# A change to a kernel

A Trainium2 kernel in raw Bass. Each change is traced through the code before it is run; then its result is given, and at the end why.

## The inputs

From the reference program:

~~~python
kernel_name = 'mk_gnn_preln_d2_gnn_r16_192b42'
~~~

The reference program's inputs, by name, type and shape:

~~~text
x: float32 [3125, 256]
src: int32 [100000]
dst: int32 [100000]
edge_attr_64: float32 [100000, 64]
edge_type_16: int32 [100000]
L0_gnn_W1: float32 [320, 256]
L0_gnn_b1: float32 [256]
L0_gnn_W2: float32 [256, 256]
L0_gnn_b2: float32 [256]
L0_gnn_Wg: float32 [320, 256]
L0_gnn_bg: float32 [256]
L0_gnn_gamma: float32 [256]
L0_gnn_beta: float32 [256]
L1_gnn_Wf: float32 [16, 256, 256]
L1_gnn_Wb: float32 [16, 256, 256]
L1_gnn_loop_weight: float32 [256, 256]
L1_gnn_forward_bias: float32 [256]
L1_gnn_backward_bias: float32 [256]
L1_gnn_self_bias: float32 [256]
~~~

## The kernel

This version passes the check below. Parts that the changes do not touch are left out, as marked.

~~~python
import concourse.bass as bass
from concourse import mybir
from contextlib import ExitStack
F32 = mybir.dt.float32
F32R = mybir.dt.float32r
I32 = mybir.dt.int32
ALU = mybir.AluOpType
ACT = mybir.ActivationFunctionType
AX = mybir.AxisListType
RMAX = bass.bass_isa.ReduceOp.max
P = 128
NODES, H, DE, RELS = 3125, 256, 64, 16
EDGES = 100000
NB = -(-NODES // P)
NPAD = NB * P
LAST = NODES - (NB - 1) * P
J = 4
SE = J * P
ST = -(-EDGES // SE)
COLS = ST * J
HK = H // P
AW = H + 2
NQ = RELS
EPS = 1e-5
NW = 15
OB = 6
SI = COLS // 8
S1 = 12
T1 = 2 * SI + NQ // 2 + 1
S2 = SI // 4 + 1
T2 = T1 + 2 * SI + 4
RG = 4
RI = P // RG
RR = COLS // RG
RP = ST // RG
GS = 4
QS = 24
assert ST == GS + QS * NQ // 2 and QS % GS == 0 and QS == NB - 1
assert ST % 2 == 0 and NQ % 2 == 0 and NB % 5 == 0 and (NB - 1) % OB == 0
assert ST % GS == 0 and COLS % RG == 0 and ST % RG == 0 and SI == S1 * (NQ // 2) + 2 == 2 * (S2 + QS)
def gnn_program(nc, x, dst_l, src_l, typ_l, ea_t, W1, b1, W2, b2, Wg, bg, gamma, beta,
                Wrel, Wl, fbias, bbias, sbias, out):
    ptab = nc.dram_tensor("ptab", (NPAD, 2 * H), F32, kind="Internal").ap()
    proj = [nc.dram_tensor(f"proj{d}", (RELS * NPAD, H), F32, kind="Internal").ap() for d in range(2)]
    sorted1 = nc.dram_tensor("sorted1", (P, COLS), F32, kind="Internal").ap()
    sorted2 = nc.dram_tensor("sorted2", (P, COLS), F32, kind="Internal").ap()
    ctx = ExitStack()
    with ctx:
        def sb(name, shape, dt=F32):
            return ctx.enter_context(nc.sbuf_tensor(name, shape, dt))
        def pb(name, shape):
            return ctx.enter_context(nc.psum_tensor(name, shape, F32))
        def sem(name):
            return ctx.enter_context(nc.semaphore(name))
# ... lines 55 to 78 left out
        dst_f = sb("dst_f", [P, COLS])
        src_f = sb("src_f", [P, COLS])
        row_src = sb("row_src", [P, COLS], I32)
# ... lines 82 to 84 left out
        row_dst = sb("row_dst", [P, COLS], I32)
# ... lines 86 to 88 left out
        gslot = sb("gslot", [P, GS, J], I32)
# ... lines 90 to 116 left out
        hT = hr[:, 0:12800].rearrange("p (c k n) -> p c k n", c=2, k=HK)
        wsp = hr[:, 12800:16896].rearrange("p (a c k f) -> p a c k f", a=2, c=2, k=HK)
        slot_iota, slot_base = srt[:, 0:P].bitcast(I32), srt[:, P:P + NB].bitcast(I32)
        onehot2 = [t.rearrange("p (a j n) -> p a j n", j=J, n=P) for t in (fa[:, 8192:8192 + GS * SE], fa[:, 4224:4224 + 3 * SE])]
        PARTS = ((1, 0), (0, 1), (0, 0))
# ... lines 122 to 125 left out
        pslots = [pu[:, 0, :], pu[:, 1, :], pg[:, 0:2, :].rearrange("p j f -> p (j f)"),
                  pg[:, 2:4, :].rearrange("p j f -> p (j f)"), pc[:, 0:2, :].rearrange("p j f -> p (j f)")]
# ... lines 128 to 151 left out
        s_wlo = sem("s_wlo")
# ... lines 153 to 165 left out
        s_in1 = sem("s_in1")
        s_out2 = sem("s_out2")
        s_plan = sem("s_plan")
        s_rows = sem("s_rows")
        s_gath = [[sem(f"s_gath{k}_{h}") for h in range(GS if k else 2)] for k in range(3)]
        s_back = sem("s_back")
        s_ea = [sem(f"s_ea{k}") for k in range(2)]
# ... lines 173 to 187 left out
        s_sagg = sem("s_sagg")
        s_sadd = sem("s_sadd")
        s_done = [None] + [sem(f"s_done{k}") for k in (1, 2)]
        s_rows2 = sem("s_rows2")
        s_xagg = [sem(f"s_xagg{k}") for k in range(3)]
        s_self = sem("s_self")
        s_selfadd = sem("s_selfadd")
# ... lines 195 to 197 left out
        s_pev = [sem(f"s_pev{k}") for k in range(5)]
        s_pst = [sem(f"s_pst{k}") for k in range(5)]
# ... lines 200 to 203 left out
        block = ctx.enter_context(nc.Block())
        def past(s, n):
            return not isinstance(s, int) or s >= n
        def evacuate(eng, copy, q, b):
            n = b % 5
            eng.wait_ge(s_proj, NB * q + b + 1)
            if b >= 5:
                eng.wait_ge(s_pst[n], 16 * (5 * q + b // 5))
            elif past(q, 1):
                eng.wait_ge(s_pst[n], 16 * 5 * q)
            copy(pstage[n].rearrange("p r f -> p (r f)"), pslots[n]).then_inc(s_pev[n], 1)
        def supertiles(eng):
            yield 0, 0, 0
            yield 1, 1, 0
            with eng.Fori(0, ST // 2 - 1) as i:
                yield 2 * i + 2, 0, i + 1
                yield 2 * i + 3, 1, i + 1
        def windows_of(eng, k, s, n):
            _, words = nc.values_load_multi_w_load_instructions(
                win[k][0:1, bass.ds(s, n)], engines=(eng.engine,), min_val=0, max_val=(1 << 24) - 1,
                skip_runtime_bounds_check_because="the program packs them")
            return [(bounded(eng, w & 31), bounded(eng, (w >> 5) & 31), (w >> 10) & 0x3FFF) for w in words]
        def bounded(eng, v):
            return eng.snap(nc.s_assert_within(v, 0, NB - 1, skip_runtime_bounds_check_because="they are blocks' numbers"))
        def quads(eng):
            for n in range(GS):
                yield n, n, 0
            with eng.Fori(1, ST // GS) as i:
                for n in range(GS):
                    yield GS * i + n, n, i
        @block.sync
        def _(sp):
            for t, a in ((dst_i, dst_l), (src_t, src_l), (typ_i, typ_l)):
                sp.dma_start(t[:, :], a).then_inc(s_idx, 16)
# ... lines 238 to 256 left out
            for s, par, pair in supertiles(sp):
                if past(s, 2):
                    sp.wait_ge(s_eal, s - 1)
                for h in range(2):
                    sp.dma_start(ea[h * DE:(h + 1) * DE, par, :],
                                 ea_t[bass.ds(s, 1), :, :].rearrange("o d e -> (o d) e")).then_inc(s_ea[par], 16)
            wv = Wrel.rearrange("(q r) (k p) f -> q p k r f", r=2, p=P)
            pv = [proj[d].rearrange("(q r b p) f -> q p b r f", r=2, b=NB, p=P) for d in range(2)]
            def load_weights(q, par):
                for kk in range(HK):
                    sp.dma_start(wraw[:, par, kk, :, :],
                                 wv[bass.ds(q, 1), :, kk, :, :].rearrange("q p r f -> (q p) r f")).then_inc(s_wrel[par], 16)
            def store_projections(q, d):
                for b in range(NB):
                    n = b % 5
                    sp.wait_ge(s_pev[n], 5 * q + b // 5 + 1)
                    sp.dma_start(pv[d][bass.ds(q - d * (NQ // 2), 1), :, b, :, :].rearrange("q p r f -> (q p) r f"),
                                 pstage[n]).then_inc(s_pst[n], 16)
            def relations(i, d, last=False):
                for u in range(2):
                    q = 2 * i + u
                    store_projections(q, d)
                    if not last:
                        sp.wait_ge(s_wlo, q + 1)
                        load_weights(q + 2, u)
            sp.wait_ge(s_core, ST)
# ... lines 283 to 291 left out
            for g in range(RG):
                sp.dma_start(key[g * RI:(g + 1) * RI, :].rearrange("i (k r) -> i k r", r=RR),
                             sorted1.rearrange("(k i) (g r) -> g i k r", i=RI, r=RR)[g]).then_inc(s_in1, 16)
            with sp.Fori(NQ // 4, NQ // 4 + 2) as i:
                relations(i, 1)
            sp.wait_ge(s_sort, T2)
            sp.dma_start(sorted2, srt[:, :]).then_inc(s_out2, 16)
            sp.wait_ge(s_out2, 16)
# ... lines 300 to 304 left out
                relations(i, 1)
            relations(NQ // 2 - 1, 1, last=True)
            for n in range(5):
                sp.wait_ge(s_pst[n], 16 * 5 * NQ)
            for b in range(0, NB - 1, OB):
                sp.wait_ge(s_final, b + OB)
                sp.dma_start(out[b * P:(b + OB) * P, :].rearrange("(b p) f -> p b f", p=P), res[:, b:b + OB, :]).then_inc(s_out, 16)
# ... lines 312 to 315 left out
        def _(pool):
            nc.gpsimd.iota(slot_iota, pattern=[[1, P]], base=0, channel_multiplier=0)
            nc.gpsimd.iota(slot_base, pattern=[[P, NB]], base=0, channel_multiplier=0)
            nc.gpsimd.memset(ident[:, :], 0.0)
            nc.gpsimd.memset(ones_row[:, :], 1.0).then_inc(s_pool, 1)
            pool.wait_ge(s_pool, 1)
            nc.gpsimd.affine_select(out=ident[:, :], in_=ident[:, :], compare_op=ALU.not_equal, fill=1.0,
                                    base=0, pattern=[[-1, P]], channel_multiplier=1).then_inc(s_memset, 1)
            def reduce_windows(k):
                pool.wait_ge(s_wmm[k], 1)
                nc.gpsimd.partition_all_reduce(wall[k].rearrange("p a s -> p (a s)"),
                                               wred.rearrange("p a s -> p (a s)"), P, RMAX).then_inc(s_wall[k], 1)
            for k in range(3):
                for c, more in ((s_xoh[k], 0), (s_xagg[k], 0), (s_xadd[k], 1)):
                    pool.sem_inc(c, NB + more)
            reduce_windows(0)
            for k in range(2):
                pool.wait_ge(s_tabst[k], 16 * ((NB + 1 - k) // 2))
            pool.wait_ge(s_ready, 1)
            for s, n, rnd in quads(pool):
                if past(s, 2):
                    pool.wait_ge(s_u, s - 1)
                    pool.wait_ge(s_gsum, s - 1)
                pool.wait_ge(s_plan, GS // 2 * rnd + n // 2 + 1)
                pool.sem_inc(s_go, 1)
                for j in range(J):
                    pool.indirect_dma_start(pbuf[:, n % 2, j, :], None, ptab[:, :],
                                            bass.IndirectOffsetOnAxis(ap=slot[:, n, j:j + 1], axis=0)
                                            ).then_inc(s_gath[0][n % 2], 16)
            pool.wait_ge(s_zero[0], 1)
            for k in (1, 2):
                if k == 2:
                    reduce_windows(1)
                for n in range(5):
                    pool.wait_ge(s_pst[n], 16 * 5 * (NQ // 2) * k)
                for s, n, rnd in quads(pool):
                    if past(s, GS):
                        pool.wait_ge(s_done[k], s - GS + 1)
                    elif k == 2:
                        pool.wait_ge(s_done[1], ST)
                    pool.wait_ge(s_rows if k == 1 else s_rows2, GS // 2 * rnd + n // 2 + 1)
                    pool.sem_inc(s_go, 1)
                    for j in range(J):
                        pool.indirect_dma_start(gbuf[:, n, j, 0:H], None, proj[k - 1][:, :],
                                                bass.IndirectOffsetOnAxis(ap=gslot[:, n, j:j + 1], axis=0)
                                                ).then_inc(s_gath[k][n], 16)
        @block.scalar
        def _(act):
            def sqrt_var(k):
                act.wait_ge(s_var[k], 1)
                nc.scalar.activation(rstd[:, :], mv[:, :, 1], ACT.Sqrt, bias=eps_t[:, 0:1]).then_inc(s_std[k], 1)
            def normalise(k, b, src, func):
                if b == 0:
                    act.wait_ge(s_norm[k], 1)
                nc.scalar.activation(acc[:, b, 0:H], src[:, b, 0:H], func, bias=nmr[:, b:b + 1],
                                     scale=rstd[:, b:b + 1]).then_inc(s_h[k], 1)
# ... lines 372 to 379 left out
            def features_high(s, par, pair):
                act.wait_ge(s_ea[par], 32 * (pair + 1))
                if past(s, 2):
                    act.wait_ge(s_u, s - 1)
                    act.wait_ge(s_g, s - 1)
                nc.scalar.copy(eas[:, par, :], ea[:, par, :]).then_inc(s_eah, 1)
            def relu_high(s, par):
                act.wait_ge(s_u, s + 1)
                if past(s, 2):
                    act.wait_ge(s_core, s - 1)
                for k in range(HK):
                    last = nc.scalar.activation(uT[:, par, 0, k, :], pu[:, k, :], ACT.Relu)
                last.then_inc(s_relu, 1)
            def gates(s, par):
                act.wait_ge(s_gsum, s + 1)
                nc.scalar.activation(gate[:, par, :, :], gate[:, par, :, :], ACT.Sigmoid).then_inc(s_gate, 1)
            def messages_high(s, par):
                act.wait_ge(s_msg, s + 1)
                if past(s, 2):
                    act.wait_ge(s_add[0], s - 1)
                nc.scalar.copy(msg[:, par, 0, :, :], gate[:, par, :, :]).then_inc(s_mhi, 1)
            def take_plan(s, n):
                nc.scalar.copy(slot[:, n:n + 2, :].rearrange("p a c -> p (a c)"),
                               src_t[:, bass.ds(J * s, 2 * J)]).then_inc(s_plan, 1)
# ... lines 404 to 427 left out
            def transposed_high(b):
                act.wait_ge(s_tr[1], b + 1)
                nc.scalar.copy(hT[:, 0, :, b * P:(b + 1) * P],
                               pa[:, b % 2, 0:H].rearrange("p (k n) -> p k n", k=HK)).then_inc(s_hhi, 1)
            for b in range(NB):
                normalise(2, b, res, ACT.Relu)
                if b >= 1:
                    transposed_high(b - 1)
            transposed_high(NB - 1)
            def relations(i, next_i, every=False):
                for u in range(2):
                    if next_i is True or u == 0:
                        weights_high(2 * i + u + 1, 1 - u, i + u)
                    for b in range(NB):
                        if every or b % 5 % 2 == 0:
                            evacuate(act, nc.scalar.copy, 2 * i + u, b)
            def weights_high(q, par, half):
                act.wait_ge(s_wrel[par], 16 * HK * (half + 1))
                if past(q, 2):
                    act.wait_ge(s_proj, NB * (q - 1))
                nc.scalar.copy(wsp[:, par, 0, :, :].rearrange("p k f -> p (k f)"),
                               wraw[:, par, :, :, :].rearrange("p k r f -> p (k r f)")).then_inc(s_whi, 1)
            weights_high(0, 0, 0)
            relations(0, True, every=True)
            with act.Fori(1, NQ // 4) as i:
                relations(i, True, every=True)
            with act.Fori(NQ // 4, NQ // 2 - 1) as i:
                relations(i, True)
            relations(NQ // 2 - 1, False)
            def take_rows2(s, n, rnd):
                for h in (n, n + 1):
                    if past(rnd, 1):
                        act.wait_ge(s_gath[2][h], 16 * J * rnd)
                    else:
                        act.wait_ge(s_gath[1][h], 16 * J * (ST // GS))
                nc.scalar.copy(gslot[:, n:n + 2, :].rearrange("p a j -> p (a j)"),
                               row_dst[:, bass.ds(J * s, 2 * J)]).then_inc(s_rows2, 1)
            act.wait_ge(s_wmm[1], 1)
            for n in range(0, GS, 2):
                take_rows2(n, n, 0)
            for b in range(NB):
                act.wait_ge(s_mean, b + 1)
                nc.scalar.copy(acc[:, b, :], iota[:, 0:1].to_broadcast([P, AW])).then_inc(s_zero[1], 1)
            with act.Fori(1, ST // GS) as i:
                for n in range(0, GS, 2):
                    take_rows2(GS * i + n, n, i)
        @block.tensor
        def _(pe):
            def transposes(k, b):
                pe.wait_ge(s_h[2 * k], b + 1)
                if b >= 2:
                    pe.wait_ge(s_hT[k], b - 1)
                for kk in range(HK):
                    last = nc.tensor.transpose(pa[:, b % 2, kk * P:(kk + 1) * P], acc[:, b, kk * P:(kk + 1) * P], ident[:, :])
                last.then_inc(s_tr[k], 1)
            def table(b):
                pe.wait_ge(s_hT[0], b + 1)
                if b >= 2:
                    pe.wait_ge(s_tabc, b - 1)
                for kk in range(HK):
                    nc.tensor.matmul(pu[:, b % 2, :], hTt[:, b % 2, kk, :], wtop[:, kk, :], start=(kk == 0), stop=False)
                nc.tensor.matmul(pu[:, b % 2, :], ones_row[:, :], brow[:, :], start=False, stop=True).then_inc(s_tab, 1)
            def own(b):
                pe.wait_ge(s_hT[1], b + 1)
                if b >= 2:
                    pe.wait_ge(s_selfadd, b - 1)
                for n, (a, c) in enumerate(PARTS):
                    for kk in range(HK):
                        last = nc.tensor.matmul(pu[:, b % 2, 0:H], hT[:, a, kk, b * P:(b + 1) * P], w2s[:, c, kk, :],
                                                start=(n == kk == 0), stop=(n == 2 and kk == HK - 1))
                last.then_inc(s_self, 1)
# ... lines 499 to 562 left out
            def sum_messages(s, par, w):
                sum_edges(0, s, par, [msg[:, par, c, :, :] for c in (1, 0)], (s_mlo, s + 1), H, w)
            def sum_messages_further(par, w):
                sum_further(0, par, [msg[:, par, c, :, :] for c in (1, 0)], H, w)
            def sum_projections(k, s, n, rnd, w):
                sum_edges(k, s, n % 2, [gbuf[:, n, :, :]], (s_gath[k][n], 16 * J * (rnd + 1)), AW, w)
                sum_further(k, n % 2, [gbuf[:, n, :, :]], AW, w)
            def sum_backward(s, n, rnd, w):
                lo, hi, wx = w
                def products2(out, at):
                    for j in range(J):
                        last = nc.tensor.matmul(out[:, 0:AW], onehot2[at // GS][:, at % GS, j, :], gbuf[:, n, j, :],
                                                start=(j == 0), stop=(j == J - 1))
                    return last
# ... lines 577 to 614 left out
                    transposes(1, b + 1)
                own(b)
            pe.wait_ge(s_selfadd, NB)
            def project(q, u, b, d):
                n = b % 5
                if b >= 5 or past(q, 1):
                    pe.wait_ge(s_pev[n], 5 * q + b // 5)
                if d:
                    nc.tensor.matmul(pslots[n].rearrange("p (r f) -> p r f", r=2), ones_k[:, :],
                                     bias_k[:, 1:2, :].to_broadcast([P, 2, H]), start=True, stop=False)
                for m, (a, c) in enumerate(PARTS):
                    for kk in range(HK):
                        last = nc.tensor.matmul(pslots[n], hT[:, a, kk, b * P:(b + 1) * P], wsp[:, u, c, kk, :],
                                                start=(not d and m == 0 and kk == 0), stop=(m == 2 and kk == HK - 1))
                last.then_inc(s_proj, 1)
            def forward_relations(i):
                for u in range(2):
                    pe.wait_ge(s_wlo, 2 * i + u + 1)
                    for b in range(NB):
                        project(2 * i + u, u, b, 0)
            forward_relations(0)
            with pe.Fori(1, NQ // 4) as i:
                forward_relations(i)
            for n, w in enumerate(windows_of(pe, 0, 0, GS)):
                sum_projections(1, n, n, 0, w)
            with pe.Fori(0, NQ // 4) as i:
                for u in range(2):
                    q = 2 * i + NQ // 2 + u
                    pe.wait_ge(s_wlo, q + 1)
                    project(q, u, 0, 1)
                    for m in range(QS):
                        project(q, u, m + 1, 1)
                        t = QS * u + m
                        if m % GS == 0:
                            w = windows_of(pe, 0, 2 * QS * i + GS + t, GS)
                        sum_projections(1, 2 * QS * i + GS + t, m % GS, 2 * QS // GS * i + 1 + t // GS, w[m % GS])
            pe.wait_ge(s_add[1], ST)
            pe.wait_ge(s_win[1], 1)
            for s, n, rnd in quads(pe):
# ... lines 654 to 657 left out
        def _(dve):
            n_link = [0]
            def link(ins):
                n_link[0] += 1
                ins.then_inc(s_dve, 1)
                dve.wait_ge(s_dve, n_link[0])
# ... lines 664 to 685 left out
            def add_own(b):
                dve.wait_ge(s_self, b + 1)
                last = nc.vector.scalar_tensor_tensor(out=res[:, b, :], in0=pu[:, b % 2, 0:H], scalar=2.0,
                                                      in1=res[:, b, :], op0=ALU.mult, op1=ALU.add)
                last.then_inc(s_selfadd, 1)
            def window_extremes(k, blk):
                v = blk.rearrange("p (s j) -> p s j", j=J)
                nc.vector.tensor_reduce(wred[:, 0, :], v, AX.X, ALU.max)
                link(nc.vector.tensor_reduce(wred[:, 1, :], v, AX.X, ALU.min))
                nc.vector.tensor_scalar(wred[:, 1, :], wred[:, 1, :], -1.0, None, ALU.mult).then_inc(s_wmm[k], 1)
# ... lines 696 to 731 left out
            def split(parts, raw):
                link(nc.vector.tensor_copy(parts[0], raw))
                nc.vector.tensor_tensor(parts[1], raw, parts[0], ALU.subtract)
            def split_row(parts, raw):
                link(nc.vector.tensor_copy(parts, raw))
                link(nc.vector.tensor_tensor(raw, raw, parts, ALU.subtract))
                link(nc.vector.tensor_scalar(parts, parts, ident[0:2, 0:1], None, ALU.mult))
                link(nc.vector.scalar_tensor_tensor(out=parts, in0=raw, scalar=ident[0:2, 1:2], in1=parts,
                                                    op0=ALU.mult, op1=ALU.add))
# ... lines 741 to 753 left out
            def add_gathered(s, par, pair):
                dve.wait_ge(s_g, s + 1)
                dve.wait_ge(s_gath[0][par], 16 * J * (pair + 1))
                if past(s, 2):
                    dve.wait_ge(s_mlo, s - 1)
                nc.vector.tensor_tensor(gate[:, par, :, :], pg[:, :, :], pbuf[:, par, :, H:2 * H], ALU.add).then_inc(s_gsum, 1)
            def features_low(s, par):
                dve.wait_ge(s_eah, s + 1)
                low = slice(DE, 2 * DE)
                nc.vector.tensor_tensor(eas[low, par, :], ea[low, par, :], eas[low, par, :], ALU.subtract).then_inc(s_eal, 1)
            def relu_low(s, par):
                dve.wait_ge(s_relu, s + 1)
                nc.vector.scalar_tensor_tensor(out=uT[:, par, 1, :, :], in0=pu[:, :, :], scalar=0.0, in1=uT[:, par, 0, :, :],
                                               op0=ALU.max, op1=ALU.subtract).then_inc(s_ulo, 1)
            def one_hot(k, s, par, keys, w):
                lo, hi, wx = w
                if past(s, 2):
                    dve.wait_ge(s_agg[k], s - 1)
                compare(k, par, lo, s, keys).then_inc(s_oh[k], 1)
            def compare(k, at, b, s, keys):
                nodes = (iota_p if k else iota[:, :]).unsqueeze(1).to_broadcast([P, J, P])
                own_keys = keys[:, bass.ds(J * s, J)].unsqueeze(2).to_broadcast([P, J, P])
                return nc.vector.scalar_tensor_tensor(out=(onehot0, onehot, onehot2[at // GS])[k][:, at % GS, :, :], in0=nodes, scalar=base[:, bass.ds(b, 1)],
                                                      in1=own_keys, op0=ALU.add, op1=ALU.is_equal)
            def messages(s, par):
                dve.wait_ge(s_core, s + 1)
                dve.wait_ge(s_gate, s + 1)
                nc.vector.tensor_tensor(gate[:, par, :, :], gate[:, par, :, :], pc[:, :, :], ALU.mult).then_inc(s_msg, 1)
            def messages_low(s, par):
                dve.wait_ge(s_mhi, s + 1)
                if past(s, 2):
                    dve.wait_ge(s_add[0], s - 1)
                nc.vector.tensor_tensor(msg[:, par, 1, :, :], gate[:, par, :, :], msg[:, par, 0, :, :],
                                        ALU.subtract).then_inc(s_mlo, 1)
            def add_sums(k, s, par, keys, width, w):
                lo, hi, wx = w
                def add_block(b):
                    dve.wait_ge(s_add[k], s + 1)
                    dve.wait_ge(s_xadd[k], wx + b)
                    dve.wait_ge(s_xagg[k], wx + b)
                    t = acc[:, bass.ds(b, 1), 0:width].rearrange("p o f -> p (o f)")
                    nc.vector.tensor_tensor(t, t, pa[:, 1 - par, 0:width], ALU.add).then_inc(s_xadd[k], 1)
                with dve.If(hi > lo):
                    compare(k, 2, bounded(dve, lo + 1), s, keys).then_inc(s_xoh[k], 1)
                dve.wait_ge(s_xadd[k], wx + lo + 1)
                if past(s, 1):
                    dve.wait_ge(s_add[k], s)
                dve.wait_ge(s_agg[k], s + 1)
                t = acc[:, bass.ds(lo, 1), 0:width].rearrange("p o f -> p (o f)")
                nc.vector.tensor_tensor(t, t, pa[:, par, 0:width], ALU.add).then_inc(s_add[k], 1)
                with dve.If(hi > lo):
                    with dve.If(hi > lo + 1):
                        with dve.Fori(lo + 2, hi + 1) as b:
                            add_block(b - 1)
                            compare(k, 2, b, s, keys).then_inc(s_xoh[k], 1)
                    add_block(hi)
                dve.sem_inc(s_done[k], 1)
            def compare2(s, n, w):
                lo, hi, wx = w
                if past(s, GS):
                    dve.wait_ge(s_agg[2], s - GS + 1)
                compare(2, n, lo, s, src_f).then_inc(s_oh[2], 1)
                if past(s, 2):
                    dve.wait_ge(s_sagg, s - 1)
                compare(2, GS + n % 2, bounded(dve, lo + 1), s, src_f).then_inc(s_soh, 1)
            def add2(s, n, w):
                lo, hi, wx = w
                def add(b, sums):
                    t = acc[:, bass.ds(b, 1), :].rearrange("p o f -> p (o f)")
                    return nc.vector.tensor_tensor(t, t, sums[:, 0:AW], ALU.add)
                dve.wait_ge(s_xadd[2], wx + lo + 2)
                if past(s, 1):
                    dve.wait_ge(s_sadd, s)
                dve.wait_ge(s_agg[2], s + 1)
                add(lo, first_sums[n]).then_inc(s_add[2], 1)
                dve.wait_ge(s_add[2], s + 1)
                dve.wait_ge(s_sagg, s + 1)
                add(bounded(dve, lo + 1), second_sums[n % 2]).then_inc(s_sadd, 1)
                with dve.If(hi > lo + 1):
                    with dve.Fori(lo + 2, hi + 1) as b:
                        dve.wait_ge(s_xadd[2], wx + b)
                        compare(2, GS + 2, b, s, src_f).then_inc(s_xoh[2], 1)
                        dve.wait_ge(s_sadd, s + 1)
                        dve.wait_ge(s_xagg[2], wx + b)
                        add(b, further_sums).then_inc(s_xadd[2], 1)
                dve.sem_inc(s_done[2], 1)
# ... lines 840 to 851 left out
                def add_block(b):
                    dve.wait_ge(s_add[0], s + 1)
                    dve.wait_ge(s_xadd[0], wx + b)
                    dve.wait_ge(s_xagg[0], wx + b)
                    t = acc[:, bass.ds(b, 1), 0:H].rearrange("p o f -> p (o f)")
                    nc.vector.tensor_tensor(t, t, pa[:, 1 - par, 0:H], ALU.add).then_inc(s_xadd[0], 1)
# ... lines 858 to 924 left out
            def weights_low(q, par):
                dve.wait_ge(s_whi, q + 1)
                nc.vector.tensor_tensor(wsp[:, par, 1, :, :].rearrange("p k f -> p (k f)"),
                                        wraw[:, par, :, :, :].rearrange("p k r f -> p (k r f)"),
                                        wsp[:, par, 0, :, :].rearrange("p k f -> p (k f)"), ALU.subtract).then_inc(s_wlo, 1)
            def sort_step(before, c):
                if not isinstance(before, int) or before > 0:
                    dve.wait_ge(s_sort, before)
                    dve.sem_inc(s_step, 1)
                top = tops[:, 8 * c:8 * c + 8]
                nc.vector.max(out=top, in_=key[:, :]).then_inc(s_sort, 1)
                dve.wait_ge(s_sort, before + 1)
                dve.sem_inc(s_step, 1)
                nc.vector.match_replace(out=key[:, :], in_to_replace=top, in_values=key[:, :], imm_value=0.0).then_inc(s_sort, 1)
            def keep_sorted(before, it, n):
                if not isinstance(it, int):
                    it = dve.snap(nc.s_assert_within(it, 0, SI - n, skip_runtime_bounds_check_because="the callers see to it"))
                dve.wait_ge(s_sort, before)
                nc.vector.tensor_copy(srt[:, bass.ds(8 * it, 8 * n)], tops[:, 0:8 * n]).then_inc(s_sort, 1)
            def forward_relations(i):
                for u in range(2):
                    weights_low(2 * i + u + 1, 1 - u)
                    before = (2 * S1 + 1) * (2 * i + u)
                    for n in range(S1):
                        sort_step(before + 2 * n, n)
                    keep_sorted(before + 2 * S1, S1 * (2 * i + u), S1)
            def sort_rest():
                rest = SI - S1 * (NQ // 2)
                before = T1 - 2 * rest - 1
                for n in range(rest):
                    sort_step(before + 2 * n, n)
                keep_sorted(before + 2 * rest, SI - rest, rest)
            def sort_region(i, u, half):
                before = T1 + (SI + 2) * i + (2 * S2 + 1) * u
                steps = S2 - u
                if u == half == 0:
                    dve.wait_ge(s_in1, 16 * RG)
                for c in range(2 * half, steps if half == QS // 2 - 1 else 2 * half + 2):
                    sort_step(before + 2 * c, c)
                if half == QS // 2 - 1:
                    keep_sorted(before + 2 * steps, SI // 2 * i + S2 * u, steps)
            weights_low(0, 0)
            forward_relations(0)
            with dve.Fori(1, NQ // 4) as i:
                forward_relations(i)
            sort_rest()
            def take_rows(k, s, n):
                table = row_src[:, :] if k == 1 else row_dst[:, :]
                if not isinstance(s, int):
                    s = dve.snap(nc.s_assert_within(s, 0, ST - 2, skip_runtime_bounds_check_because="an If sees to the last"))
                nc.vector.tensor_copy(gslot[:, n:n + 2, :].rearrange("p a j -> p (a j)"),
                                      table[:, bass.ds(J * s, 2 * J)]).then_inc(s_rows, 1)
            def order_by_source():
                dve.wait_ge(s_back, 16 * RG * (P // RI))
                key_i, blk_i = key[:, :].bitcast(I32), src_blk.bitcast(I32)
                link(nc.vector.tensor_scalar(row_dst[:, :], key_i, 16, 4095, ALU.logical_shift_right, ALU.bitwise_and))
                link(nc.vector.tensor_copy(src_f[:, :], row_dst[:, :]))
                link(nc.vector.tensor_scalar(blk_i, key_i, 23, 31, ALU.logical_shift_right, ALU.bitwise_and))
                link(nc.vector.tensor_copy(src_blk, blk_i))
                link(nc.vector.tensor_scalar(row_dst[:, :], key_i, 65535, None, ALU.bitwise_and))
                window_extremes(1, src_blk)
# ... lines 986 to 993 left out
                for b in range(NB):
                    nc.vector.scalar_tensor_tensor(out=res[:, b, :], in0=acc[:, b, 0:H], scalar=inv[:, b:b + 1],
                                                   in1=res[:, b, :], op0=ALU.mult, op1=ALU.add).then_inc(done, 1)
            take_rows(1, 0, 0)
            take_rows(1, 2, 2)
            w = windows_of(dve, 0, 0, GS)
            one_hot(1, 0, 0, dst_f, w[0])
            for n in range(1, GS):
                one_hot(1, n, n % 2, dst_f, w[n])
                add_sums(1, n - 1, 1 - n % 2, dst_f, AW, w[n - 1])
                if n == 2:
                    take_rows(1, GS, 0)
            with dve.Fori(0, NQ // 4) as i:
                with dve.If(i > NQ // 4 - 2):
                    order_by_source()
                for u in range(2):
                    q = 2 * i + NQ // 2 + u
                    for m in range(QS):
                        s = 2 * QS * i + GS + QS * u + m
                        if m % GS == 0:
                            w = windows_of(dve, 0, s - 1, GS + 1)
                        if m % 2 == 1:
                            with dve.If(i < 2):
                                sort_region(i, u, m // 2)
                        one_hot(1, s, m % 2, dst_f, w[m % GS + 1])
                        add_sums(1, s - 1, 1 - m % 2, dst_f, AW, w[m % GS])
                        if m % 2 == 0 and not (u == 1 and m == QS - 2):
                            take_rows(1, s + 2, (m + 2) % GS)
                        elif m % 2 == 0:
                            with dve.If(i < NQ // 4 - 1):
                                take_rows(1, s + 2, (m + 2) % GS)
                        if (m + 1) % 5 % 2 == 1:
                            evacuate(dve, nc.vector.tensor_copy, q, m + 1)
                        if m == 1 and u == 0:
                            weights_low(q + 1, 1)
                        elif m == 1:
                            with dve.If(i < NQ // 4 - 1):
                                weights_low(q + 1, 0)
            w = windows_of(dve, 0, ST - 1, 1)[0]
            add_sums(1, ST - 1, 1, dst_f, AW, w)
            dve.wait_ge(s_xadd[1], w[2] + w[1] + 1)
# ... lines 1035 to 1039 left out
            dve.wait_ge(s_zero[1], NB)
            def backward_quad(i, last=False):
                w = windows_of(dve, 1, GS * i, GS + (0 if last else 2))
                for n in range(GS):
                    if n + 2 < len(w):
                        compare2(GS * i + n + 2, (n + 2) % GS, w[n + 2])
                    add2(GS * i + n, n, w[n])
                return w
            for n in range(5):
                dve.wait_ge(s_pst[n], 16 * 5 * NQ)
            for n, w in enumerate(windows_of(dve, 1, 0, 2)):
                compare2(n, n, w)
            backward_quad(0)
            with dve.Fori(1, ST // GS - 1) as i:
                backward_quad(i)
            w = backward_quad(ST // GS - 1, last=True)[-1]
            dve.wait_ge(s_xadd[2], w[2] + w[1] + 1)
            dve.wait_ge(s_sadd, ST)
            mean(2, s_final)
_INS = ['x', 'dst_l', 'src_l', 'typ_l', 'ea_t', 'W1', 'b1', 'W2', 'b2', 'Wg', 'bg', 'gamma', 'beta',
        'Wrel', 'Wl', 'fbias', 'bbias', 'sbias']
def kernel(**inputs):
# ... lines 1062 to 1064 left out
    def order(a, fill):
        a = np.asarray(a)
        full = np.full((ST * SE,) + a.shape[1:], fill, a.dtype)
        full[:EDGES] = a
        return full.reshape((ST, P, J) + a.shape[1:])
# ... lines 1070 to 1083 left out
    for name in _INS:
        a = np.ascontiguousarray(named[name])
        arrays["in_" + name] = a
        args.append(nc.dram_tensor("in_" + name, a.shape, mybir.dt.from_np(a.dtype), kind="ExternalInput").ap())
    args.append(nc.dram_tensor("out_0", (NODES, H), F32, kind="ExternalOutput").ap())
# ... lines 1089 to 1092 left out
~~~

## The check

Each version is built for the chip and then run in the instruction-level simulator with its race detector on. The run must end, and the outputs must be finite and agree with the reference within bounds. A version can fail by a data race, a semaphore race, a deadlock, NaN or inf, wrong values, a read of memory that it has not written, or a refusal by the build. The simulator fills memory that was never written with NaN and refuses most reads of bytes that still belong to an earlier tile.

## Change 1, to the kernel above

~~~diff
--- before.py
+++ after.py
@@ -28,13 +28,14 @@
 S1 = 12
 T1 = 2 * SI + NQ // 2 + 1
 S2 = SI // 4 + 1
-T2 = T1 + 2 * SI + 4
 RG = 4
 RI = P // RG
 RR = COLS // RG
 RP = ST // RG
 GS = 4
 QS = 24
+QQ = QS // GS
+T2 = T1 + (2 * GS + 1) * QQ * (NQ // 4) + 5
 assert ST == GS + QS * NQ // 2 and QS % GS == 0 and QS == NB - 1
 assert ST % 2 == 0 and NQ % 2 == 0 and NB % 5 == 0 and (NB - 1) % OB == 0
 assert ST % GS == 0 and COLS % RG == 0 and ST % RG == 0 and SI == S1 * (NQ // 2) + 2 == 2 * (S2 + QS)
@@ -166,7 +167,7 @@
         s_in1 = sem("s_in1")
         s_out2 = sem("s_out2")
         s_plan = sem("s_plan")
-        s_rows = sem("s_rows")
+        s_rows = [None] + [sem(f"s_rows{k}") for k in (1, 2)]
         s_gath = [[sem(f"s_gath{k}_{h}") for h in range(GS if k else 2)] for k in range(3)]
         s_back = sem("s_back")
         s_ea = [sem(f"s_ea{k}") for k in range(2)]
@@ -188,7 +189,6 @@
         s_sagg = sem("s_sagg")
         s_sadd = sem("s_sadd")
         s_done = [None] + [sem(f"s_done{k}") for k in (1, 2)]
-        s_rows2 = sem("s_rows2")
         s_xagg = [sem(f"s_xagg{k}") for k in range(3)]
         s_self = sem("s_self")
         s_selfadd = sem("s_selfadd")
@@ -204,13 +204,18 @@
         block = ctx.enter_context(nc.Block())
         def past(s, n):
             return not isinstance(s, int) or s >= n
-        def evacuate(eng, copy, q, b):
-            n = b % 5
+        def loop(eng, first, end):
+            eng.addr_align(256)
+            return eng.Fori(first, end)
+        def place(q, b):
+            return (GS, q) if b == 0 else ((b - 1) % GS, QQ * q + (b - 1) // GS)
+        def quad_place(q, r, n):
+            return n, QQ * q + r
+        def evacuate(eng, copy, q, b, at):
+            n, use = at
             eng.wait_ge(s_proj, NB * q + b + 1)
-            if b >= 5:
-                eng.wait_ge(s_pst[n], 16 * (5 * q + b // 5))
-            elif past(q, 1):
-                eng.wait_ge(s_pst[n], 16 * 5 * q)
+            if past(use, 1):
+                eng.wait_ge(s_pst[n], 16 * use)
             copy(pstage[n].rearrange("p r f -> p (r f)"), pslots[n]).then_inc(s_pev[n], 1)
         def supertiles(eng):
             yield 0, 0, 0
@@ -223,6 +228,9 @@
                 win[k][0:1, bass.ds(s, n)], engines=(eng.engine,), min_val=0, max_val=(1 << 24) - 1,
                 skip_runtime_bounds_check_because="the program packs them")
             return [(bounded(eng, w & 31), bounded(eng, (w >> 5) & 31), (w >> 10) & 0x3FFF) for w in words]
+        def bounded_to(eng, v, most):
+            return v if isinstance(v, int) else eng.snap(nc.s_assert_within(
+                v, 0, most, skip_runtime_bounds_check_because="an If sees to the last"))
         def bounded(eng, v):
             return eng.snap(nc.s_assert_within(v, 0, NB - 1, skip_runtime_bounds_check_because="they are blocks' numbers"))
         def quads(eng):
@@ -231,6 +239,9 @@
             with eng.Fori(1, ST // GS) as i:
                 for n in range(GS):
                     yield GS * i + n, n, i
+        def forward_quads(eng, i, u):
+            with loop(eng, 0, QQ) as r:
+                yield r, GS + 2 * QS * i + QS * u + GS * r, 2 * QQ * i + QQ * u + r + 1
         @block.sync
         def _(sp):
             for t, a in ((dst_i, dst_l), (src_t, src_l), (typ_i, typ_l)):
@@ -268,8 +279,8 @@
                                  wv[bass.ds(q, 1), :, kk, :, :].rearrange("q p r f -> (q p) r f")).then_inc(s_wrel[par], 16)
             def store_projections(q, d):
                 for b in range(NB):
-                    n = b % 5
-                    sp.wait_ge(s_pev[n], 5 * q + b // 5 + 1)
+                    n, use = place(q, b)
+                    sp.wait_ge(s_pev[n], use + 1)
                     sp.dma_start(pv[d][bass.ds(q - d * (NQ // 2), 1), :, b, :, :].rearrange("q p r f -> (q p) r f"),
                                  pstage[n]).then_inc(s_pst[n], 16)
             def relations(i, d, last=False):
@@ -305,7 +316,7 @@
                 relations(i, 1)
             relations(NQ // 2 - 1, 1, last=True)
             for n in range(5):
-                sp.wait_ge(s_pst[n], 16 * 5 * NQ)
+                sp.wait_ge(s_pst[n], 16 * NQ * (1 if n == GS else QQ))
             for b in range(0, NB - 1, OB):
                 sp.wait_ge(s_final, b + OB)
                 sp.dma_start(out[b * P:(b + OB) * P, :].rearrange("(b p) f -> p b f", p=P), res[:, b:b + OB, :]).then_inc(s_out, 16)
@@ -347,13 +358,13 @@
                 if k == 2:
                     reduce_windows(1)
                 for n in range(5):
-                    pool.wait_ge(s_pst[n], 16 * 5 * (NQ // 2) * k)
+                    pool.wait_ge(s_pst[n], 16 * (NQ // 2) * k * (1 if n == GS else QQ))
                 for s, n, rnd in quads(pool):
                     if past(s, GS):
                         pool.wait_ge(s_done[k], s - GS + 1)
                     elif k == 2:
                         pool.wait_ge(s_done[1], ST)
-                    pool.wait_ge(s_rows if k == 1 else s_rows2, GS // 2 * rnd + n // 2 + 1)
+                    pool.wait_ge(s_rows[k], GS // 2 * rnd + n // 2 + 1)
                     pool.sem_inc(s_go, 1)
                     for j in range(J):
                         pool.indirect_dma_start(gbuf[:, n, j, 0:H], None, proj[k - 1][:, :],
@@ -434,13 +445,33 @@
                 if b >= 1:
                     transposed_high(b - 1)
             transposed_high(NB - 1)
-            def relations(i, next_i, every=False):
+            def take_rows(k, s, n, rnd):
+                for h in (n, n + 1):
+                    if past(rnd, 1):
+                        act.wait_ge(s_gath[k][h], 16 * J * rnd)
+                    elif k == 2:
+                        act.wait_ge(s_gath[1][h], 16 * J * (ST // GS))
+                nc.scalar.copy(gslot[:, n:n + 2, :].rearrange("p a j -> p (a j)"),
+                               (row_src if k == 1 else row_dst)[:, bass.ds(J * s, 2 * J)]).then_inc(s_rows[k], 1)
+            def forward_relations(i):
                 for u in range(2):
-                    if next_i is True or u == 0:
-                        weights_high(2 * i + u + 1, 1 - u, i + u)
+                    weights_high(2 * i + u + 1, 1 - u, i + u)
                     for b in range(NB):
-                        if every or b % 5 % 2 == 0:
-                            evacuate(act, nc.scalar.copy, 2 * i + u, b)
+                        evacuate(act, nc.scalar.copy, 2 * i + u, b, place(2 * i + u, b))
+            def backward_relations(i, last=False):
+                for u in range(2):
+                    q = 2 * i + NQ // 2 + u
+                    if not (last and u):
+                        weights_high(q + 1, 1 - u, i + NQ // 4 + u)
+                    evacuate(act, nc.scalar.copy, q, 0, place(q, 0))
+                    for r, s, t in forward_quads(act, i, u):
+                        for n in range(GS):
+                            evacuate(act, nc.scalar.copy, q, GS * r + 1 + n, quad_place(q, r, n))
+                            if n % 2 == 1 and not (last and u):
+                                take_rows(1, s + GS + n - 1, n - 1, t + 1)
+                            elif n % 2 == 1:
+                                with act.If(r < QQ - 1):
+                                    take_rows(1, bounded_to(act, s + GS + n - 1, ST - 2), n - 1, t + 1)
             def weights_high(q, par, half):
                 act.wait_ge(s_wrel[par], 16 * HK * (half + 1))
                 if past(q, 2):
@@ -448,29 +479,24 @@
                 nc.scalar.copy(wsp[:, par, 0, :, :].rearrange("p k f -> p (k f)"),
                                wraw[:, par, :, :, :].rearrange("p k r f -> p (k r f)")).then_inc(s_whi, 1)
             weights_high(0, 0, 0)
-            relations(0, True, every=True)
-            with act.Fori(1, NQ // 4) as i:
-                relations(i, True, every=True)
-            with act.Fori(NQ // 4, NQ // 2 - 1) as i:
-                relations(i, True)
-            relations(NQ // 2 - 1, False)
-            def take_rows2(s, n, rnd):
-                for h in (n, n + 1):
-                    if past(rnd, 1):
-                        act.wait_ge(s_gath[2][h], 16 * J * rnd)
-                    else:
-                        act.wait_ge(s_gath[1][h], 16 * J * (ST // GS))
-                nc.scalar.copy(gslot[:, n:n + 2, :].rearrange("p a j -> p (a j)"),
-                               row_dst[:, bass.ds(J * s, 2 * J)]).then_inc(s_rows2, 1)
+            forward_relations(0)
+            with loop(act, 1, NQ // 4) as i:
+                forward_relations(i)
+            for t in range(2):
+                for n in range(0, GS, 2):
+                    take_rows(1, GS * t + n, n, t)
+            with act.Fori(0, NQ // 4 - 1) as i:
+                backward_relations(i)
+            backward_relations(NQ // 4 - 1, last=True)
             act.wait_ge(s_wmm[1], 1)
             for n in range(0, GS, 2):
-                take_rows2(n, n, 0)
+                take_rows(2, n, n, 0)
             for b in range(NB):
                 act.wait_ge(s_mean, b + 1)
                 nc.scalar.copy(acc[:, b, :], iota[:, 0:1].to_broadcast([P, AW])).then_inc(s_zero[1], 1)
-            with act.Fori(1, ST // GS) as i:
+            with loop(act, 1, ST // GS) as i:
                 for n in range(0, GS, 2):
-                    take_rows2(GS * i + n, n, i)
+                    take_rows(2, GS * i + n, n, i)
         @block.tensor
         def _(pe):
             def transposes(k, b):
@@ -615,39 +641,39 @@
                     transposes(1, b + 1)
                 own(b)
             pe.wait_ge(s_selfadd, NB)
-            def project(q, u, b, d):
-                n = b % 5
-                if b >= 5 or past(q, 1):
-                    pe.wait_ge(s_pev[n], 5 * q + b // 5)
+            def project(q, u, b, at, d):
+                n, use = at
+                w = wsp[:, u, :, :, :] if isinstance(u, int) else wsp[:, bass.ds(u, 1), :, :, :].rearrange("p o c k f -> p (o c) k f")
+                if past(use, 1):
+                    pe.wait_ge(s_pev[n], use)
                 if d:
                     nc.tensor.matmul(pslots[n].rearrange("p (r f) -> p r f", r=2), ones_k[:, :],
                                      bias_k[:, 1:2, :].to_broadcast([P, 2, H]), start=True, stop=False)
                 for m, (a, c) in enumerate(PARTS):
                     for kk in range(HK):
-                        last = nc.tensor.matmul(pslots[n], hT[:, a, kk, b * P:(b + 1) * P], wsp[:, u, c, kk, :],
+                        last = nc.tensor.matmul(pslots[n], hT[:, a, kk, b * P:(b + 1) * P], w[:, c, kk, :],
                                                 start=(not d and m == 0 and kk == 0), stop=(m == 2 and kk == HK - 1))
                 last.then_inc(s_proj, 1)
             def forward_relations(i):
                 for u in range(2):
                     pe.wait_ge(s_wlo, 2 * i + u + 1)
                     for b in range(NB):
-                        project(2 * i + u, u, b, 0)
+                        project(2 * i + u, u, b, place(2 * i + u, b), 0)
             forward_relations(0)
             with pe.Fori(1, NQ // 4) as i:
                 forward_relations(i)
             for n, w in enumerate(windows_of(pe, 0, 0, GS)):
                 sum_projections(1, n, n, 0, w)
-            with pe.Fori(0, NQ // 4) as i:
-                for u in range(2):
-                    q = 2 * i + NQ // 2 + u
-                    pe.wait_ge(s_wlo, q + 1)
-                    project(q, u, 0, 1)
-                    for m in range(QS):
-                        project(q, u, m + 1, 1)
-                        t = QS * u + m
-                        if m % GS == 0:
-                            w = windows_of(pe, 0, 2 * QS * i + GS + t, GS)
-                        sum_projections(1, 2 * QS * i + GS + t, m % GS, 2 * QS // GS * i + 1 + t // GS, w[m % GS])
+            with loop(pe, 0, NQ // 2) as i:
+                q = i + NQ // 2
+                pe.wait_ge(s_wlo, q + 1)
+                u = pe.snap(nc.s_assert_within(q & 1, 0, 1))
+                project(q, u, 0, place(q, 0), 1)
+                for m in range(QS):
+                    project(q, u, m + 1, place(q, m + 1), 1)
+                    if m % GS == 0:
+                        w = windows_of(pe, 0, QS * i + GS + m, GS)
+                    sum_projections(1, QS * i + GS + m, m % GS, QQ * i + 1 + m // GS, w[m % GS])
             pe.wait_ge(s_add[1], ST)
             pe.wait_ge(s_win[1], 1)
             for s, n, rnd in quads(pe):
@@ -954,26 +980,16 @@
                 for n in range(rest):
                     sort_step(before + 2 * n, n)
                 keep_sorted(before + 2 * rest, SI - rest, rest)
-            def sort_region(i, u, half):
-                before = T1 + (SI + 2) * i + (2 * S2 + 1) * u
-                steps = S2 - u
-                if u == half == 0:
-                    dve.wait_ge(s_in1, 16 * RG)
-                for c in range(2 * half, steps if half == QS // 2 - 1 else 2 * half + 2):
-                    sort_step(before + 2 * c, c)
-                if half == QS // 2 - 1:
-                    keep_sorted(before + 2 * steps, SI // 2 * i + S2 * u, steps)
+            def sort_second(quads_before, c, last=False):
+                before = T1 + (2 * GS + 1) * quads_before + 2 * c
+                sort_step(before, c)
+                if last:
+                    keep_sorted(before + 2, GS * quads_before, c + 1)
             weights_low(0, 0)
             forward_relations(0)
-            with dve.Fori(1, NQ // 4) as i:
+            with loop(dve, 1, NQ // 4) as i:
                 forward_relations(i)
             sort_rest()
-            def take_rows(k, s, n):
-                table = row_src[:, :] if k == 1 else row_dst[:, :]
-                if not isinstance(s, int):
-                    s = dve.snap(nc.s_assert_within(s, 0, ST - 2, skip_runtime_bounds_check_because="an If sees to the last"))
-                nc.vector.tensor_copy(gslot[:, n:n + 2, :].rearrange("p a j -> p (a j)"),
-                                      table[:, bass.ds(J * s, 2 * J)]).then_inc(s_rows, 1)
             def order_by_source():
                 dve.wait_ge(s_back, 16 * RG * (P // RI))
                 key_i, blk_i = key[:, :].bitcast(I32), src_blk.bitcast(I32)
@@ -994,41 +1010,32 @@
                 for b in range(NB):
                     nc.vector.scalar_tensor_tensor(out=res[:, b, :], in0=acc[:, b, 0:H], scalar=inv[:, b:b + 1],
                                                    in1=res[:, b, :], op0=ALU.mult, op1=ALU.add).then_inc(done, 1)
-            take_rows(1, 0, 0)
-            take_rows(1, 2, 2)
             w = windows_of(dve, 0, 0, GS)
             one_hot(1, 0, 0, dst_f, w[0])
             for n in range(1, GS):
                 one_hot(1, n, n % 2, dst_f, w[n])
                 add_sums(1, n - 1, 1 - n % 2, dst_f, AW, w[n - 1])
-                if n == 2:
-                    take_rows(1, GS, 0)
-            with dve.Fori(0, NQ // 4) as i:
-                with dve.If(i > NQ // 4 - 2):
+            def forward_sums(i, u, sorting=False, last=False):
+                if not last:
+                    weights_low(2 * i + NQ // 2 + u + 1, 1 - u)
+                for r, s, t in forward_quads(dve, i, u):
+                    w = windows_of(dve, 0, s - 1, GS + 1)
+                    for n in range(GS):
+                        one_hot(1, s + n, n % 2, dst_f, w[n + 1])
+                        add_sums(1, s + n - 1, 1 - n % 2, dst_f, AW, w[n])
+                        if sorting:
+                            sort_second(2 * QQ * i + QQ * u + r, n, last=(n == GS - 1))
+            dve.wait_ge(s_in1, 16 * RG)
+            with dve.Fori(0, NQ // 8) as i:
+                for u in range(2):
+                    forward_sums(i, u, sorting=True)
+            for c in range(2):
+                sort_second(QQ * (NQ // 4), c, last=(c == 1))
+            for i in range(NQ // 8, NQ // 4):
+                if i == NQ // 4 - 1:
                     order_by_source()
                 for u in range(2):
-                    q = 2 * i + NQ // 2 + u
-                    for m in range(QS):
-                        s = 2 * QS * i + GS + QS * u + m
-                        if m % GS == 0:
-                            w = windows_of(dve, 0, s - 1, GS + 1)
-                        if m % 2 == 1:
-                            with dve.If(i < 2):
-                                sort_region(i, u, m // 2)
-                        one_hot(1, s, m % 2, dst_f, w[m % GS + 1])
-                        add_sums(1, s - 1, 1 - m % 2, dst_f, AW, w[m % GS])
-                        if m % 2 == 0 and not (u == 1 and m == QS - 2):
-                            take_rows(1, s + 2, (m + 2) % GS)
-                        elif m % 2 == 0:
-                            with dve.If(i < NQ // 4 - 1):
-                                take_rows(1, s + 2, (m + 2) % GS)
-                        if (m + 1) % 5 % 2 == 1:
-                            evacuate(dve, nc.vector.tensor_copy, q, m + 1)
-                        if m == 1 and u == 0:
-                            weights_low(q + 1, 1)
-                        elif m == 1:
-                            with dve.If(i < NQ // 4 - 1):
-                                weights_low(q + 1, 0)
+                    forward_sums(i, u, last=(u == 1 and i == NQ // 4 - 1))
             w = windows_of(dve, 0, ST - 1, 1)[0]
             add_sums(1, ST - 1, 1, dst_f, AW, w)
             dve.wait_ge(s_xadd[1], w[2] + w[1] + 1)
@@ -1046,11 +1053,11 @@
                     add2(GS * i + n, n, w[n])
                 return w
             for n in range(5):
-                dve.wait_ge(s_pst[n], 16 * 5 * NQ)
+                dve.wait_ge(s_pst[n], 16 * NQ * (1 if n == GS else QQ))
             for n, w in enumerate(windows_of(dve, 1, 0, 2)):
                 compare2(n, n, w)
             backward_quad(0)
-            with dve.Fori(1, ST // GS - 1) as i:
+            with loop(dve, 1, ST // GS - 1) as i:
                 backward_quad(i)
             w = backward_quad(ST // GS - 1, last=True)[-1]
             dve.wait_ge(s_xadd[2], w[2] + w[1] + 1)
~~~

### Trace

1. Hunks in order.
 - Constants: QQ = 6, and T2 becomes T1 + 9·6·4 + 5.
 - Semaphores: s_rows becomes a pair and s_rows2 goes.
 - Helpers: `loop` adds addr_align. `place` and `quad_place` remap pslots, pstage, s_pev and s_pst. `evacuate` takes `at`. `bounded_to` and `forward_quads` are new.
 - SP: store slots and final s_pst counts.
 - Pool: s_pst counts, `s_rows[k]`.
 - ACT: all evacuations, plus `take_rows` for k=1 and k=2 (gslot, row_src, row_dst, s_gath).
 - PE: one loop over q with a runtime `u` into wsp.
 - DVE: `sort_second`, no rows or evacuations, weights_low moved to the start of each relation, `order_by_source` unrolled, final s_pst counts.

2. Constants. NB=25, ST=196, COLS=784, SI=98, S2=25, T1=196+8+1=205, T2=205+216+5=426 (formerly 405). ST/GS=49.

3. Slot map. `place(q, b)` gives slot 4, use q for b=0. For b=1..24 it gives slot (b-1)%4, use 6q+(b-1)//4. `quad_place(q, r, n)` for b=4r+1+n gives slot n, use 6q+r, which is the same pair. b=24 gives slot 3, use 6q+5, and the next relation's b=4 gives 6q+6. PE waits `s_pev[n]` >= use, ACT waits `16 * use` on s_pst, SP waits use+1. At q=8, b=1: PE waits 48, ACT waits 768, SP waits 49. Totals per slot are 96 uses for 0..3 and 16 for slot 4, matching `16 * NQ * (1 if n == GS else QQ)`. Pool's k=1 count is 48 uses or 8, k=2 twice that. The counts close.

4. Do slots share a bank? pu holds 512 fp32 per slot, and each two-row piece of pg and pc is 2·256 fp32 = 2 KiB, so the five slots are the same pieces as before. PE rewrites a slot only after `s_pev[n]` from the evacuating copy itself, which is the completion increment the Trainium skill's PSUM page asks for.

5. Sort counting. `before = T1 + 9 * quads_before + 2 * c`. First quad: 205, 207, 209, 211, keep_sorted waits 213 and raises s_sort to 214 = 205+9. Middle, quad 12: starts at 313. Last looped quad is 2·6·1+6+5=23: starts at 412 and ends at 421. The tail uses 421 and 423, keep waits 425, final 426 = T2. srt writes: 32 columns from 32·quad, so 23 ends at 768, and the tail writes 768..784. Snap bound is SI-4=94 against 4·23=92. 96+2=98 steps sort all 784 keys. Rewriting tops in the next quad waits for the keep's increment, so that reuse is ordered.

6. Can SP's wait for T2 block the sort? SP first runs `relations(i, 1)` for i=4,5, storing q=8..11 and loading up to weights 13. DVE finishes sorting after `forward_sums(1, 1)`, whose last sums is add_sums(98) and last one-hot 99. PE issues sum 98 before project(11,24), so nothing from q=12 is needed. The two tail sorts follow at once. ACT may stall at its second use of a slot in q=12 (use 73 wants store 72 of q=12), but DVE does not depend on that. No cycle here.

7. DVE now waits `s_in1` before the loop. It raised s_sort to T1 in sort_rest beforehand; the key loads print before SP's backward relations. The lines that store sorted1 are left out, unchanged. The DVE also calls weights_low(9) at the start: it needs s_whi 10, thus weights_high(9), thus s_wrel[1] for the fifth load and s_proj 200. The load and s_proj 200 are forward work. That holds.

8. General relation q: DVE begins with weights_low(q+1), after ending add_sums of the previous quad except its last supertile. ACT's weights_high(q+1) wants s_proj >= 25q. PE's project(q-1,24) precedes the last sum of q-1 and follows a sum whose one-hot DVE has already issued. ACT must first finish its last take_rows in q-1, examined next. Half index: q+1=2i+9+u gives i+4+u for both parities, as passed. At q=15 both engines skip weights 16.

9. Rows on ACT. Initial t=0,1: four increments, t=1 waiting 64 on slot gathers. In the loop, s=4+48i+24u+4r is quad t=12i+6u+r+1, and rows for quad t+1 wait `16 * J * (t+1)`, meaning gathers of rounds 0..t are complete. So gslot is not overwritten while an indirect DMA reads it. Total: 4 + 47·2 = 98 = 2·49. Could a later round fill the count early? Round t+1 on that slot needs this very s_rows increment, so no.

10. Does that wait cycle? Gathers of slots 2,3 in round t need s_done[1] >= s, which is add_sums(s-1), executed at n=0 of DVE's quad. PE's sum s-1 precedes project b=4r+1, which ACT has already evacuated. For slots 0,1 the need is s-3 and s-2, earlier still. The rows of round t were copied one quad before. Free of a cycle, the ACT wait for weights_high in step 8 completes too.

11. Last rows: i=3, u=1, s=172+4r. r=4, n=3 gives start 194 = ST-2, within the bound; r=5 is skipped by `act.If(r < QQ - 1)`. For k=2 the first rows wait s_wmm[1] and gathers 64·49; counts in s_rows[2] are then 2·rnd+n//2+1 as Pool waits.

12. row_src is now read by ACT. Who writes it? Those lines are left out. It precedes the forward phase in DVE's old use only as far as printed; ACT has since waited on many DVE results, s_wlo-dependent projections among them, so a DVE write from index preparation would be ordered. Values below 16·3200=51200 are exact in ScalarE's fp32. An int32 SBUF copy there is already used for `take_plan`.

13. PE operands. q=i+8, u=q&1 matches the parity in which weights were placed (q even, par 0). `wsp[:, bass.ds(u, 1), ...]` merges a size-1 dim with c, leaving [p, c, k, f]. Sum indices: 24i+4+m, round 6i+1+m//4, last i=7, m=23: 195 and round 48. Correct. weights_high rewrites a parity after s_proj 25(q-1), i.e. relation q-2 fully projected.

14. DVE windows: five words from s-1, one_hot uses w[n+1], add_sums w[n]. Last quad s=192 reads 191..195. Parity n%2 equals s parity. Then add_sums(195). `order_by_source` runs once at i=3, so link's static counts stay right; it waits s_back.

15. Removed DVE evacuations: are backward PSUM writes still after the last ACT read? DVE waits all s_pst before compare2, and those stores follow the ACT copies. PE's consumption lines are partly left out; its products need the one-hots that follow that wait.

16. Pool formerly got DVE progress through s_rows before round 0. It still waits s_zero[0] and all forward s_pst, and later DVE forward work touches tops, key, srt, wraw and wsp, which remain live during gathers and so cannot share gbuf.

17. Weighing: no fault found. The riskiest new access is ACT's overwrite of gslot, closed by `act.wait_ge(s_gath[k][h], 16 * J * rnd)`. Residual risk lies in the left-out row_src writer and the builder's handling of addr_align and the runtime parity. The forecast is a pass.

Verdict before the run: it passes the check (chance of passing: 80 in 100).

### Result

The version passed the check. It also gave the right result on a Trainium2 chip.

## Why change 1 passed

A near version deadlocked:

~~~text
DeadlockException: Deadlock detected!
simulate(): machine quiescent with 5 timeline(s) still parked — deadlock:
  The program has branches, so an instruction said to be still to come may never run.
  Core 0: DVE is stuck at I-12246 (TensorLoad, kernel.py:227): s_pst4 (Sem213) is 256 and must be >= 1280. Everything found on this core that adds to it has run; SP I-1089 (DMACopy, kernel.py:284) is the last in program order.
  Core 0: PE is stuck at I-6604 (EventSemaphore, just before kernel.py:600): s_oh2 (Sem176) is 0 and must be >= 1. DVE I-12249 (TensorScalarPtr, kernel.py:802) would add 1, but comes 3 instructions after I-12246, where DVE is stuck; 11 more instructions would add to it.
[cut]
~~~

From that version to this one:

~~~diff
--- before.py
+++ after.py
@@ -1054,5 +1054,5 @@
                 return w
             for n in range(5):
-                dve.wait_ge(s_pst[n], 16 * 5 * NQ)
+                dve.wait_ge(s_pst[n], 16 * NQ * (1 if n == GS else QQ))
             for n, w in enumerate(windows_of(dve, 1, 0, 2)):
                 compare2(n, n, w)
~~~

The change renumbers the five projection slots. Under `place(q, b)` block 0 alone takes slot 4, and the other 24 blocks take slots 0 to 3, six each (`QQ` = 24 / 4). Over 16 relations slot 4 is therefore stored 16 times and each other slot 96 times, so `s_pst` ends at 16·16 = 256 and 16·96 = 1536. The old even split gave 5·16 = 80 stores and 1280 for every slot.

Every absolute wait on `s_pst` has to move with that map. The near version left DVE's wait before `compare2` at `16 * 5 * NQ` = 1280. The message shows the result: `s_pst4` is 256, everything that adds to it has run, and PE waits for the `s_oh2` increment that DVE would make after its wait. The line `dve.wait_ge(s_pst[n], 16 * NQ * (1 if n == GS else QQ))` asks for 256 and 1536.

By the code the stale value was also too small for slots 0 to 3, where 1280 is reached 16 stores early; whether that would race is not run. SP's last wait and Pool's two waits use the same split. The rule comes from the code and the message: a wait above the semaphore's final total never ends.

The trace in hindsight. The forecast was right. Step 3 decided it by recounting 96 and 16 uses per slot; step 15 noted that DVE makes this wait before `compare2`.

Step 10 is false in "Gathers of slots 2,3 in round t need s_done[1] >= s". Pool waits for the supertile minus 3, so slot 3 needs s but slot 2 needs s-1, met by `add_sums(s-2)`. That is earlier, so the no-cycle finding stands.

Step 7 rested on the left-out store of sorted1, step 12 on the left-out writer of `row_src` and the unseen types of `slot` and `src_t`, and step 16 on an inference about what shares memory with `gbuf`. The passes settle the doubts about `addr_align` and the runtime parity for this kernel.

To carry over. When a change deals work over slots unevenly, recount each slot's final semaphore total and check every absolute wait on it, on every engine, against that total: too high hangs, and too low passes early.
